# A change to a kernel

A Trainium2 kernel in raw Bass. Each change is traced through the code before it is run; then its result is given, and at the end why.

## The inputs

The reference program's inputs, by name, type and shape:

~~~text
x: float32 [6250, 128]
src: int32 [100000]
dst: int32 [100000]
edge_weight: float32 [100000]
L0_gnn_W_pre: float32 [128, 128]
L0_gnn_b_pre: float32 [128]
L0_gnn_W_conv: float32 [3, 128, 128]
L0_gnn_b_conv: float32 [3, 128]
L0_gnn_W_upd: float32 [3, 256, 128]
L0_gnn_b_upd: float32 [3, 128]
L1_gnn_W1: float32 [128, 128]
L1_gnn_b1: float32 [128]
L1_gnn_WA: float32 [128, 128]
L1_gnn_WB: float32 [4, 128]
L1_gnn_W2: float32 [128, 256]
L1_gnn_b2: float32 [128]
L2_gnn_W1: float32 [257, 128]
L2_gnn_b1: float32 [128]
L2_gnn_W2: float32 [128, 128]
L2_gnn_b2: float32 [128]
L2_gnn_U1: float32 [256, 128]
L2_gnn_c1: float32 [128]
L2_gnn_U2: float32 [128, 128]
L2_gnn_c2: float32 [128]
L3_gnn_W_msg: float32 [128, 128]
L3_gnn_b_msg: float32 [128]
L3_gnn_W_att: float32 [256, 1]
L3_gnn_b_att: float32 [1]
L3_gnn_W_ih: float32 [384, 128]
L3_gnn_b_ih: float32 [384]
L3_gnn_W_hh: float32 [384, 128]
L3_gnn_b_hh: float32 [384]
L3_gnn_gamma: float32 [128]
L3_gnn_beta: float32 [128]
~~~

## The kernel

This version passes the check below. Parts that the changes do not touch are left out, as marked.

~~~python
import concourse.bass as bass
from concourse import mybir
from contextlib import ExitStack
D = 128
N = 6250
E = 100000
P = 128
BLOCKS = -(-N // P)
NP_ = BLOCKS * P
TILES = -(-E // P)
GROUP = 4
RING = 16
SLOTS = -(-(TILES + BLOCKS - 1) // RING) * RING
SJ = -(-(SLOTS + GROUP) // P)
SPAD = SJ * P
# ... lines 16 to 20 left out
LOOPS = SLOTS // RING
CB = 7
CH = CB * P
CHUNKS = BLOCKS // CB
MIX = 4
# ... lines 26 to 28 left out
PARTS = 3
LAYERS = 3
# ... lines 31 to 33 left out
ES = 256
ES_TILES = -(-E // ES)
CHUNK = 2048
CUTS = -(-E // CHUNK) - 1
STRIP = 8
KEYS = BLOCKS * STRIP
STRIPS = (NP_ + CUTS) // STRIP + 1
VB = -(-STRIPS * STRIP // P)
SPB = P // STRIP
VB_COLS = [min(SPB, STRIPS - u * SPB) * STRIP for u in range(VB)]
BODY = 8
BSLOTS = -(-(ES_TILES + STRIPS + 1) // BODY) * BODY
# ... lines 46 to 57 stand in the diff
L1, L2 = 0, 1
PAIRS = VB // 2
# ... lines 60 to 89 left out
UNIT = {unit_: u for u, unit_ in enumerate(UNITS)}
def evacs(u):
    return EVAC[:u + 1].count(EVAC[u])
def gnn(nc, io, out):
    fp32, i32, bf16, fp16 = mybir.dt.float32, mybir.dt.int32, mybir.dt.bfloat16, mybir.dt.float16
    DVE = mybir.EngineType.DVE
    ALU, ACT = mybir.AluOpType, mybir.ActivationFunctionType
    ctx = ExitStack()
    with ctx:
        def sb(name, shape, dt=fp32):
            return ctx.enter_context(nc.sbuf_tensor(name, shape, dt))
        def sem(name):
            return ctx.enter_context(nc.semaphore(name))
        def dram(name, shape, dt=fp32):
            return nc.dram_tensor(name, shape, dt)
        A_d = dram("A_d", [P, A_ROWS, KEYS], fp16)
        plan_d = dram("plan_d", [4 * BPAD], i32)
        tab1 = dram("tab_L1", [NP_, W_L1])
        tab2 = dram("tab_L2", [NP_, D])
        real_d = dram("real_d", [VB, P], bf16)
# ... lines 110 to 114 left out
        pl = sb("planes", [P, 6, NP_])
        chunk = lambda p, c: pl[:, p, c * CH:(c + 1) * CH]
        block_of = lambda p, b: pl[:, p, b * P:(b + 1) * P]
        rg = sb("rg", [P, 2624])
# ... lines 119 to 133 stand in the diff
        matA = sb("matA", [P, len(MATS_A0), D])
        matB = sb("matB", [P, len(MATS_B), D])
        cols = sb("cols", [P, len(COLS)])
# ... lines 137 to 145 left out
        fl = sb("fl", [P, SJ, 2], i32)
        fli = sb("fli", [P, SJ, 2], i32)
        flf = sb("flf", [P, SJ, 2])
# ... lines 149 to 154 stand in the diff
        B = lambda name: matB[:, MATS_B.index(name), :]
        col = lambda name: cols[:, COLS.index(name):COLS.index(name) + 1]
        over_blocks = lambda name, k: brow[:, ROWS.index(name), :].rearrange("p (o d) -> p o d", o=1).broadcast_to([P, k, D])
        ps = ctx.enter_context(nc.psum_tensor("ps", [P, 8, 512], fp32))
        flat = ps[:, :, :].rearrange("p b n -> p (b n)")
        unit = lambda u, n=CH: flat[:, (u % 4) * 1024:(u % 4) * 1024 + n]
        ld_first, ld_cst, ld_x, ld_wA, ld_wB, ld_misc = (sem(f"ld_{n}") for n in ("first", "cst", "x", "wA", "wB", "misc"))
        ld_slots = sem("ld_slots")
        st_slots = sem("st_slots")
        slot_step, slot_values, slot_rows, slot_turned, slot_out = (sem(f"slot_{n}") for n in ("step", "values", "rows", "turned", "out"))
        c_parts, st_c = sem("c_parts"), sem("st_c")
# ... lines 166 to 171 left out
        top = sem("top")
# ... lines 173 to 175 left out
        out_A, out_V = sem("out_A"), sem("out_V")
        normed, normed_by_v = sem("normed"), sem("normed_by_v")
        ld_plan, ld_pairs, st_plan, ld_row = (sem(n) for n in ("ld_plan", "ld_pairs", "st_plan", "ld_row"))
        planned = sem("planned")
        hots_ready, counted, evacuated = sem("hots_ready"), sem("counted"), sem("evacuated")
        src_ready = sem("src_ready")
        strip_out = [sem(f"strip_out{b}") for b in range(BODY)]
        q_top, q_mid, q_low = sem("q_top"), sem("q_mid"), sem("q_low")
        a_in = [sem(f"a_in{b}") for b in range(ABUF)]
        agg_done, agg_summed, agg_top, agg_rest, agg_mid, agg_low = (sem(f"agg_{n}") for n in ("done", "summed", "top", "rest", "mid", "low"))
        agg_half = sem("agg_half")
        new_done, new_out = sem("new_done"), sem("new_out")
        next_done, next_rest = sem("next_done"), sem("next_rest")
        ld_x2 = sem("ld_x2")
        rows2_done, rows2_out = sem("rows2_done"), sem("rows2_out")
        unlooped = sem("unlooped")
# ... lines 192 to 196 left out
        split_step, split_done, folded, agg_out = sem("split_step"), sem("split_done"), sem("folded"), sem("agg_out")
# ... lines 198 to 225 left out
        out_sem = {"A": out_A, "V": out_V}
# ... lines 227 to 240 left out
        rows_view = lambda p, w=D: pl[:, p, :].rearrange("p (b d) -> p b d", d=w)
# ... lines 242 to 248 left out
        got_w, eq, dlr, dlLr = (scaled[:, 2, n * P:(n + 1) * P] for n in range(4))
        wpart = scaled[:, 3, 0:3 * P // 2].bitcast(bf16).rearrange("p (k e) -> p k e", k=PARTS)
# ... lines 251 to 257 stand in the diff
        mean = scaled[:, 0, 0:BLOCKS * MIX].rearrange("p (b m) -> p b m", m=MIX)
        mrest = scaled[:, 1, 0:BLOCKS * MIX].rearrange("p (b m) -> p b m", m=MIX)
        mpart = scaled[:, 2, 0:BLOCKS * PARTS * MIX // 2].bitcast(bf16).rearrange("p (b k m) -> p b k m", k=PARTS, m=MIX)
# ... lines 261 to 277 left out
        got2 = pl[:, 0, 0:BJ * 2 * ES].bitcast(i32).rearrange("p (j c e) -> p j c e", j=BJ, c=2)
        big = [pl[:, 1, 0:BJ * ES], rg[:, 0:BJ * ES], pl[:, 5, 0:BJ * ES], pl[:, 5, BJ * ES:2 * BJ * ES]]
# ... lines 280 to 287 stand in the diff
        no_weights = oh[:, 384:384 + P // 2].bitcast(fp16)
        one_col = oh[:, 448:449].bitcast(bf16)[:, 0:1]
        when = oh[:, 456:456 + 8 * BJ].rearrange("p (n j) -> p n j", j=BJ)
        when_i = oh[:, 540:540 + 8 * BJ].bitcast(i32).rearrange("p (n j) -> p n j", j=BJ)
        plan_i = oh[:, 624:624 + 4 * BJ].bitcast(i32).rearrange("p (j c) -> p j c", c=4)
        tiles_f = oh[:, 672:672 + 3 * BK].rearrange("p (n k) -> p n k", k=BK)
# ... lines 294 to 317 stand in the diff
        c_blk = all_planes[:, 4 * NP_:6 * NP_].bitcast(fp16).rearrange("p (b v k) -> p b v k", b=ABUF, k=BLOCKS)
        c_at = lambda u: (u + ABUF // 2) % ABUF
# ... lines 320 to 325 left out
        ps_rows = lambda u: ps[0:VB_COLS[u], 2 + u % 2, u // 2 % 2 * P:(u // 2 % 2 + 1) * P]
        ps_agg3 = lambda b: ps[:, 4 + b % 2, 0:P]
# ... lines 328 to 339 left out
            return s + (CREDIT + p * SLOTS + 1)
        def added(p, s):
# ... lines 342 to 350 stand in the diff
                blk[0:1, bass.ds(slot, GROUP)], engines=[engine], min_val=0, max_val=NP_ - P,
                skip_runtime_bounds_check_because="the set-up clamps them")[1]
# ... lines 353 to 357 left out
        def _(sp):
# ... lines 359 to 375 left out
            def table(stage, t, plane, w=D):
                both = pl[:, plane:plane + 2, :].rearrange("p a n -> p (a n)")
                for c in range(CHUNKS):
                    await_out(sp, stage, c)
                    sp.dma_start(dram_rows(t)[:, c * CB:(c + 1) * CB, :],
                                 both[:, c * CB * w:(c + 1) * CB * w].rearrange("p (b d) -> p b d", d=w)).then_inc(tab_written, 16)
            def load_rows(it, q):
                sp.wait_ge(run_ready, it * QPL + q + 1)
                s0 = it * RING + q * GROUP
                sp.dma_start(rowbc[:, q], rows_d[:, bass.ds(s0, GROUP), :].rearrange("(o c) g e -> o c (g e)", o=1).broadcast_to([P, 2, GROUP * P])
# ... lines 386 to 420 stand in the diff
            sp.dma_start(blk[0:1, :], blk_d[:].rearrange("(o s) -> o s", o=1)).then_inc(ld_blk, 16)
            for c in range(CHUNKS):
                sp.wait_ge(elem, c + 1)
                sp.dma_start(dram_rows(x_keep)[:, c * CB:(c + 1) * CB, :], rows_view(2)[:, c * CB:(c + 1) * CB, :]).then_inc(x_moved, 16)
# ... lines 425 to 530 left out
        def _(dve):
# ... lines 532 to 602 left out
            dve.tensor_copy(small[:, 3:5, :].rearrange("p c j -> p j c"), unit(UNIT["slot", 0], 2 * SJ).rearrange("p (j c) -> p j c", c=2)).then_inc(out_V, 1)
# ... lines 604 to 652 left out
            def step(ins):
                planned_so_far[0] += 1
                ins.then_inc(planned, 1)
                dve.wait_ge(planned, planned_so_far[0])
# ... lines 657 to 726 left out
            step(dve.tensor_scalar(big_f[3], big_i[2], 1.0, None, ALU.add))
# ... lines 728 to 736 stand in the diff
            dve.tensor_tensor(cbias[:, :], unit(UNIT["fold", 0])[:, LAYERS * D:LAYERS * D + LAYERS],
                              cols[:, COLS.index("u0"):COLS.index("u0") + LAYERS], ALU.add).then_inc(out_V, 1)
            for c in range(CHUNKS + 1):
                if c < CHUNKS:
                    dve.wait_ge(q_top, c + 1)
                    if c >= 2:
                        dve.wait_ge(q_low, c - 1)
                    dve.tensor_tensor(by_block(hb_rest[:, c % 2, :]), by_block(unit(UNIT["q0", c])), q_rows[0][:, c * CB:(c + 1) * CB, 0, :],
                                      ALU.subtract).then_inc(out_V, 1)
                if c >= 1:
# ... lines 747 to 787 stand in the diff
                    dve.wait_ge(ld_x2, 16)
                dve.wait_ge(rows2_done, c + 1)
                dve.tensor_tensor(x, x, by_block(ps_rows2(c)), ALU.add).then_inc(rows2_out, 1)
# ... lines 791 to 827 stand in the diff
                        if chunk_at(u, AT_SCALE) is not None:
# ... lines 829 to 831 left out
            dve.memset(pl[:, 0, :], 0.0).then_inc(elem, 1)
# ... lines 833 to 851 left out
            def mix_step(it, q, more=True):
                one_hots(dlT, q + 1, it * RING + (q + 1) * GROUP).then_inc(sel_ready, 1)
                first = blocks_at(DVE, it * RING + q * GROUP)
                for g in range(GROUP):
# ... lines 856 to 858 left out
                    at = pl[:, 4, bass.ds(first[g], MIX + 1)]
                    dve.tensor_tensor(at, at, ps[:, 2 * (s % 4) + 1, 0:MIX + 1], ALU.add)
                    at = pl[:, 0:MIX, bass.ds(first[g], P)]
# ... lines 862 to 958 left out
            for c in range(CHUNKS + 3):
# ... lines 960 to 963 left out
                if c >= 3:
# ... lines 965 to 967 left out
                    dve.tensor_copy(att[:, k, :], unit(UNIT["t3", c - 3], CH + SIDE * CB)[:, CH:].rearrange("p (b d) -> p b d", d=SIDE)).then_inc(out_V, 1)
            dve.tensor_copy(off_row[:, 0:P], iota)
            dve.tensor_scalar(off_row[:, P:2 * P], iota, float(P), None, ALU.add)
            dve.wait_ge(out_V, evacs(UNIT["t3", CHUNKS - 1]))
# ... lines 972 to 975 left out
            def split(u):
                w = VB_COLS[u]
# ... lines 978 to 991 stand in the diff
                        t = q * TWOS + k
                        if k == 0:
                            for u in (2 * q, 2 * q + 1):
                                dve.wait_ge(c_in[u % ABUF], 16 * (u // ABUF + 1))
# ... lines 996 to 999 left out
                        dve.tensor_tensor(weight[t % 3][:, :, :, 0:n], gate[:, t % 4, :, :, 0:n], c_blk[:, c_at(2 * q):c_at(2 * q) + 2, :, 2 * k:2 * k + n],
                                          ALU.mult).then_inc(weighted, 1)
# ... lines 1002 to 1028 left out
        def _(act):
# ... lines 1030 to 1053 left out
            for c in range(CHUNKS + 1):
                if c < CHUNKS:
                    await_unit(act, "q0", c)
                    act.activation(q_rows[0][:, c * CB:(c + 1) * CB, 0, :], by_block(unit(UNIT["q0", c])), ACT.Copy).then_inc(q_top, 1)
                if c >= 1:
                    await_out(act, "q0", c - 1)
# ... lines 1060 to 1094 stand in the diff
                        if chunk_at(u, AT_NORM) is not None:
                            act.wait_ge(elem, chunk_at(u, AT_NORM) + 1)
# ... lines 1097 to 1219 left out
        def _(pe):
# ... lines 1221 to 1311 left out
            for c in range(CHUNKS):
                rows_of("q0", c, [(2, A("c0"))], lambda: await_out(pe, "pre_T", c))
            await_out(pe, "q0", CHUNKS - 1)
# ... lines 1315 to 1332 stand in the diff
                if j >= 2:
                    pe.wait_ge(slot_out, j - 1)
# ... lines 1335 to 1337 left out
            def turn_rows(c):
                pe.wait_ge(new_out, (LAYERS - 1) * BLOCKS + CB * (c + 1))
                if c >= 2:
                    pe.wait_ge(rows2_out, c - 1)
# ... lines 1342 to 1379 stand in the diff
            pe.wait_ge(agg_rest, LAYERS * VB)
            pe.wait_ge(ld_wB, 16)
# ... lines 1382 to 1389 stand in the diff
                elif name == "G":
                    product(name, c, [(B("WA"), 5)], lambda: await_out(pe, "H", c))
# ... lines 1392 to 1506 left out
            def fold(b):
                pe.wait_ge(split_done, b + 2)
                if b >= 2:
# ... lines 1510 to 1516 stand in the diff
            for q in range(PAIRS + 1):
# ... lines 1518 to 1551 left out
    io = {}
    io["x"] = np.concatenate([g["x"], np.zeros((NP_ - N, D), g["x"].dtype)])
    pad = TPAD * P - E
    i32 = g["dst"].dtype
# ... lines 1556 to 1558 left out
    rows = [src, dst, np.concatenate([far, dst[:-1]]), np.concatenate([dst[1:], far])]
# ... lines 1560 to 1601 left out
    arrays, io = {}, {}
    for name, a in lay_out(inputs).items():
        arrays[f"in_{name}"] = a
        io[name] = nc.dram_tensor(f"in_{name}", a.shape, _mybir.dt.from_np(a.dtype), kind="ExternalInput").ap()
# ... lines 1606 to 1609 left out
~~~

## The check

Each version is built for the chip and then run in the instruction-level simulator with its race detector on. The run must end, and the outputs must be finite and agree with the reference within bounds. A version can fail by a data race, a semaphore race, a deadlock, NaN or inf, wrong values, a read of memory that it has not written, or a refusal by the build. The simulator fills memory that was never written with NaN and refuses most reads of bytes that still belong to an earlier tile. The race detector takes semaphore waits and drains, with what follows from them, as order. Queue order serves between TensorE's matmuls and transposes, except in the row-tile case below; on another engine it does not order a compute instruction's write after an earlier compute instruction's read, whatever the distance. It also counts as data races, when nothing orders them, two engines on one PSUM bank and 32-partition quadrant, reads included; two matmuls from different row tiles of one tiling mode into one bank and quadrant; and two Pool instructions in which different Q7 cores both read or both write the same 16 partitions, the cores being counted from each operand's start partition. A wait on an engine's compute instruction covers its earlier compute instructions. Most reads of SBUF or PSUM bytes last written under another tensor's name are refused, padding included.

## Change 1, to the kernel above

~~~diff
--- before.py
+++ after.py
@@ -46,12 +46,18 @@
 BJ = -(-BSLOTS // P)
 BPAD = BJ * P
 BK = -(-ES_TILES // P)
-BANKS = 8
+BANKS = 4
 DUMMY = VB * SPB
 A_ROWS = DUMMY + BODY
 PLAN = BPAD + 1 + 3 * BJ + 2 * BK + KEYS + VB
 HOTS = 4
 ABUF = 4
+ABLK = 3
+FIRST_AT = 440
+LAST_STEP = FIRST_AT + SPB * (VB + 2) - SPB + 26
+AT_UNLOOP, AT_HOT = (-8, -6), -4
+AT_S0, AT_S1, AT_S2, AT_TOP, AT_REST, AT_MID, AT_LOW = 20, 21, 22, 24, 29, 30, 35
+NEW_LAG, NEW_PE, NEW_ACT, NEXT_PE, NEXT_TOP, NEXT_REST, NEXT_MID, NEXT_LOW = 3, 5, 7, 10, 12, 17, 19, 24
 PLAN_LATER, PLAN_TILES, PLAN_ROWS, PLAN_REAL, PLAN_KEYS, PLAN_LOW = 5, 6, 12, 13, 20, 21
 SLOT_AT, SLOT_STEP, SLOT_TURN, SLOT_OUT = 3, 6, 1, 2
 SLOT_DMAS = 11
@@ -119,15 +125,14 @@
         ring = rg[:, 0:RING * W_L1].rearrange("p (r w) -> p r w", w=W_L1)
         onehot = sb("onehot", [P, 2, GROUP, P])
         scaled = sb("scaled", [P, 4, MIX * P])
-        idxT = sb("idxT", [P, SPAD], i32)
-        dlT = sb("dlT", [P, SPAD])
+        tabs = sb("tabs", [P, 3 * SPAD])
+        idxT, dlT, dlLT = tabs[:, 0:SPAD].bitcast(i32), tabs[:, SPAD:2 * SPAD], tabs[:, 2 * SPAD:3 * SPAD]
         firsts = sb("firsts", [P, 2, CUTS])
         firsts_i = sb("firsts_i", [P, CUTS], i32)
         vrel = sb("vrel", [P, VB])
         real_row = sb("real_row", [P, ABUF, P], bf16)
         att = sb("att", [P, BLOCKS, SIDE])
         cbias = sb("cbias", [P, LAYERS])
-        dlLT = sb("dlLT", [P, SPAD])
         blk = sb("blk", [1, SPAD], i32)
         cst = sb("cst", [P, 2 * P])
         slot_id = sb("slot_id", [P, SJ])
@@ -149,6 +154,7 @@
         nt = sb("nt", [P, SJ, 2])
         tsi = sb("tsi", [P, SJ], i32)
         bsi = sb("bsi", [P, SJ], i32)
+        agg_room = sb("agg_room", [P, 6 * P])
         ident, iota = cst[:, 0:P], cst[:, P:2 * P]
         A = lambda name: matA[:, MATS_A0.index(name), :]
         A3 = lambda name: matA[:, MATS_A3.index(name), :]
@@ -251,7 +257,7 @@
         rr = scaled[:, 3, 3 * P // 2:5 * P // 2].bitcast(bf16).rearrange("p (c e) -> p c e", c=2)
         rest = scaled[:, 3, 3 * P:4 * P]
         slots_of = lambda t, j: t[:, j * P:(j + 1) * P]
-        ps_slots = lambda j: ps[:, 6 + j % 2, 0:3 * P]
+        ps_slots = lambda j: ps[:, j % 2, 0:3 * P]
         upper, ones = (pl[:, 4, 4 * SPAD + k * P:4 * SPAD + (k + 1) * P] for k in range(2))
         cw = dlT[0:1, 0:2 * D].rearrange("p (c d) -> p c d", c=2)
         cpart = dlT[0:1, 2 * D:4 * D].bitcast(bf16).rearrange("p (c d) -> p c d", c=4)[:, 0:3, :]
@@ -280,8 +286,9 @@
         big_f = [b.rearrange("p (j e) -> p j e", j=BJ) for b in big]
         big_i = [b.bitcast(i32).rearrange("p (j e) -> p j e", j=BJ) for b in big]
         under = pl[:, 1, 0:VB * CUTS].rearrange("p (u k) -> p u k", u=VB)
-        colT = pl[:, 0, 0:4 * BPAD].rearrange("p (w h s) -> p w h s", w=2, h=2)
-        steps = pl[0:1, 5, 0:4 * BPAD].bitcast(i32)
+        keys_flat = tabs[:, 0:2 * BPAD]
+        keyT = keys_flat.rearrange("p (h s) -> p h s", h=2)
+        steps = pl[0:1, 5, NP_ - 4 * BPAD:NP_].bitcast(i32).rearrange("p (s c) -> p s c", c=4)
         oh = onehot[:, :, :, :].rearrange("p a g n -> p (a g n)")
         key_row = oh[:, 0:KEYS // 2].bitcast(fp16)
         off_row = oh[:, 256:256 + P].bitcast(bf16)
@@ -294,24 +301,34 @@
         tiles_i = oh[:, 688:688 + 2 * BK].bitcast(i32).rearrange("p (n k) -> p n k", k=BK)
         key_hot = rg[:, 0:HOTS * KEYS].bitcast(fp16).rearrange("p (b h n) -> p b h n", b=HOTS, h=2)
         src_hot = rg[:, HOTS * KEYS:HOTS * (KEYS + 2 * P)].bitcast(fp16).rearrange("p (b n t) -> p b n t", b=2, t=2 * HOTS)
-        count_up = pl[:, 1, 2600:2600 + HOTS * P].bitcast(fp16).rearrange("p (n t) -> p n t", t=2 * HOTS)
-        src_val = pl[:, 1, 3200:3200 + BPAD].bitcast(fp16).rearrange("p (h s) -> p h s", h=2)
+        count_up = pl[:, 1, 4480:4480 + HOTS * P].bitcast(fp16).rearrange("p (n t) -> p n t", t=2 * HOTS)
+        src_flat = pl[:, 1, 3200:3200 + BPAD].bitcast(fp16)
+        src_val = src_flat.rearrange("p (h s) -> p h s", h=2)
         strips = scaled[:, :, :].rearrange("p a n -> p (a n)")[:, 0:BODY * KEYS // 2].bitcast(fp16).rearrange("p (b n) -> p b n", b=BODY)
         all_planes = pl[:, :, :].rearrange("p a n -> p (a n)")
         q_rows = [all_planes[:, 3 * NP_ + at:3 * NP_ + at + 3 * NP_ // 2].bitcast(bf16).rearrange("p (b t n) -> p b t n", t=PARTS, n=P) for at in (0, 3 * NP_ // 2)]
         by_block = lambda t: t.rearrange("p (b n) -> p b n", n=P)
-        a_blk = [pl[:, b // 2, (b % 2) * (NP_ // 2):(b % 2 + 1) * (NP_ // 2)].bitcast(fp16).rearrange("p (v k) -> p v k", k=BLOCKS)
-                 for b in range(ABUF)]
-        agg_parts = rg[:, 0:4 * 3 * P // 2].bitcast(bf16).rearrange("p (b k n) -> p b k n", b=4, k=3)
-        real_hot = rg[:, 768:768 + 4 * P].bitcast(bf16).rearrange("p (b n) -> p b n", b=4)
-        agg_left = rg[:, 1280:1280 + 2 * P].rearrange("p (b n) -> p b n", b=2)
-        next_left = rg[:, 1536:1536 + 2 * P].rearrange("p (b n) -> p b n", b=2)
-        agg_sum = rg[:, 1792:1792 + 2 * 2 * P].rearrange("p (b k n) -> p b k n", b=2, k=2)
-        ps_agg = lambda u: ps[0:VB_COLS[u], u % 2, 0:PARTS * P]
-        ps_part = lambda u, t: ps[0:VB_COLS[u], u % 2, t * P:(t + 1) * P]
-        ps_new = lambda b: ps[:, 2 + b % 2, 0:P]
-        ps_next = lambda b: ps[:, 4 + b % 2, 0:P]
-        ps_rows2 = lambda c: flat[:, (2 + c % 2) * 1024:(2 + c % 2) * 1024 + CH]
+        a_blk = [all_planes[:, b * (NP_ // 2):(b + 1) * (NP_ // 2)].bitcast(fp16).rearrange("p (v k) -> p v k", k=BLOCKS) for b in range(ABLK)]
+        agg_parts = pl[:, 1, 4992:4992 + 4 * 3 * P // 2].bitcast(bf16).rearrange("p (b k n) -> p b k n", b=4, k=3)
+        real_hot = pl[:, 1, 5760:5760 + 4 * P].bitcast(bf16).rearrange("p (b n) -> p b n", b=4)
+        agg_left = agg_room[:, 4 * P:6 * P].rearrange("p (b n) -> p b n", b=2)
+        next_left = oh[:, 768:768 + 2 * P].rearrange("p (b n) -> p b n", b=2)
+        agg_sum = agg_room[:, 0:4 * P].rearrange("p (b k n) -> p b k n", b=2, k=2)
+        ps_agg = lambda u: ps[0:VB_COLS[u], 4 + u % 2, 0:PARTS * P]
+        ps_part = lambda u, t: ps[0:VB_COLS[u], 4 + u % 2, t * P:(t + 1) * P]
+        ps_new = lambda b: ps[:, 6, b % 2 * P:(b % 2 + 1) * P]
+        ps_next = lambda b: ps[:, 7, b % 2 * P:(b % 2 + 1) * P]
+        ps_rows2 = lambda c: flat[:, c % 2 * 1024:c % 2 * 1024 + CH]
+        agg_parts3 = rg[:, 0:4 * 3 * P // 2].bitcast(bf16).rearrange("p (b k n) -> p b k n", b=4, k=3)
+        real_hot3 = rg[:, 768:768 + 4 * P].bitcast(bf16).rearrange("p (b n) -> p b n", b=4)
+        agg_left3 = rg[:, 1280:1280 + 2 * P].rearrange("p (b n) -> p b n", b=2)
+        def strips_in(u):
+            return min((u + 1) * SPB + ES_TILES, BSLOTS - 1)
+        def load_at(u):
+            return strips_in(u) + BODY
+        def dense_at(step, offset):
+            d = step - FIRST_AT - offset
+            return d // SPB if d >= 0 and d % SPB == 0 else None
         def chunk_at(u, step):
             return (u - step) // CB if u >= step and (u - step) % CB == 0 else None
         realT = oh[0:VB, 704:704 + P // 2].bitcast(bf16)
@@ -342,9 +359,9 @@
             return s + (CREDIT + p * (SLOTS + 1) + 2)
         def selected(p, q):
             return q + (p * (QUADS + 1) - (1 if p > L2 else 0) + 1)
-        def steps_at(engine, at, n, top):
+        def steps_at(engine, slot, n, first, last, top):
             return nc.values_load_multi_w_load_instructions(
-                steps[0:1, bass.ds(at, n)], engines=[engine], min_val=0, max_val=top,
+                steps[0:1, slot:slot + n, first:last + 1], engines=[engine], min_val=0, max_val=top,
                 skip_runtime_bounds_check_because="the set-up takes banks modulo their number, and rows from the strips and the dummies")[1]
         def blocks_at(engine, slot):
             return nc.values_load_multi_w_load_instructions(
@@ -386,35 +403,38 @@
                              ).then_inc(rows_in[q], 16)
                 sp.dma_start(w9[0:9, q, :], w_d[:, bass.ds(s0, GROUP), :].rearrange("k g e -> k (g e)")).then_inc(rows_in[q], 16)
             sp.wait_ge(planned, PLAN_ROWS)
-            for at, n, cut in ((0, 2, slice(0, 2)), (2 * BPAD, 1, slice(2, 3)), (3 * BPAD, 1, slice(3, 4))):
-                sp.dma_start(plan_d[at:at + n * BPAD].rearrange("(j q c) -> q j c", q=P, c=n), plan_i[:, :, cut],
-                             allow_slow_non_contiguous=True).then_inc(st_plan, 16)
-            sp.wait_ge(st_plan, 48)
+            sp.dma_start(plan_d[:].rearrange("(j q c) -> q j c", q=P, c=4), plan_i[:, :, :], allow_slow_non_contiguous=True).then_inc(st_plan, 16)
+            sp.wait_ge(st_plan, 16)
             await_unit(sp, "t_keys", 4)
-            sp.dma_start(steps, plan_d[:].rearrange("(o s) -> o s", o=1)).then_inc(ld_row, 16)
+            sp.dma_start(steps, plan_d[:].rearrange("(o s c) -> o s c", o=1, c=4)).then_inc(ld_row, 16)
             await_out(sp, "t_real", 0)
             sp.dma_start(real_d[:, :], realT).then_inc(st_plan, 16)
+            def load_block(n):
+                u = n % VB
+                k = VB_COLS[u] // STRIP
+                if n < VB:
+                    for t in range(strips_in(u) - BODY + 1, strips_in(u) + 1):
+                        sp.wait_ge(strip_out[t % BODY], 16 * (t // BODY + 2))
+                if n >= ABLK:
+                    sp.wait_ge(agg_done, n - ABLK + 1)
+                if n == 2 * VB + ABUF:
+                    sp.dma_start(rows_view(5), io["x"].rearrange("(b p) d -> p b d", p=P)).then_inc(ld_x2, 16)
+                sp.dma_start(real_row[:, n % ABLK, :], real_d[u:u + 1, :].broadcast_to([P, P])).then_inc(a_in[n % ABLK], 16)
+                sp.dma_start(a_blk[n % ABLK][:, 0:VB_COLS[u]].rearrange("p (g r) k -> p g (r k)", r=STRIP), A_d[:, u * SPB:u * SPB + k, :]).then_inc(a_in[n % ABLK], 16)
             sp.wait_ge(ld_row, 16)
+            sp.wait_ge(st_plan, 32)
+            loaded = 0
             for s in range(BSLOTS):
                 b = s % BODY
                 if b == 0:
-                    rows = steps_at(mybir.EngineType.SP, 3 * BPAD + s, BODY, A_ROWS - 1)
+                    rows = steps_at(mybir.EngineType.SP, s, BODY, 3, 3, A_ROWS - 1)
                 sp.wait_ge(evacuated, BANKS + s + 1)
                 sp.dma_start(A_d[:, bass.ds(rows[b], 1), :], strips[:, b:b + 1, :]).then_inc(strip_out[b], 16)
-            for b in range(BODY):
-                sp.wait_ge(strip_out[b], 16 * (BSLOTS // BODY + 1))
-            sp.wait_ge(st_plan, 64)
-            sp.wait_ge(hots_ready, BSLOTS)
-            sp.wait_ge(src_ready, BSLOTS // HOTS)
-            for n in range(LAYERS * VB):
-                u = n % VB
-                k = VB_COLS[u] // STRIP
-                if n >= ABUF:
-                    sp.wait_ge(agg_done, n - ABUF + 1)
-                if n == 2 * VB + ABUF:
-                    sp.dma_start(rows_view(5), io["x"].rearrange("(b p) d -> p b d", p=P)).then_inc(ld_x2, 16)
-                sp.dma_start(real_row[:, n % ABUF, :], real_d[u:u + 1, :].broadcast_to([P, P])).then_inc(a_in[n % ABUF], 16)
-                sp.dma_start(a_blk[n % ABUF][:, 0:VB_COLS[u]].rearrange("p (g r) k -> p g (r k)", r=STRIP), A_d[:, u * SPB:u * SPB + k, :]).then_inc(a_in[n % ABUF], 16)
+                if loaded < VB and s == load_at(loaded):
+                    load_block(loaded)
+                    loaded += 1
+            for n in range(loaded, LAYERS * VB):
+                load_block(n)
             sp.wait_ge(slot_out, SJ)
             sp.dma_start(blk_d[:].rearrange("(j q) -> q j", q=P), bsi[:, :], allow_slow_non_contiguous=True).then_inc(st_blk, 16)
             sp.wait_ge(st_blk, 16)
@@ -728,9 +748,14 @@
             assert planned_so_far[0] == PLAN_LOW
             await_unit(dve, "t_real", 0)
             dve.tensor_copy(realT, unit(UNIT["t_real", 0], P)[0:VB]).then_inc(out_V, 1)
+            dve.wait_ge(st_c, 16)
             for k in range(5):
                 await_unit(dve, "t_keys", k)
-                dve.tensor_copy(colT.rearrange("p w h s -> p (w h s)")[:, k * 1024:(k + 1) * 1024], unit(UNIT["t_keys", k], 1024)).then_inc(out_V, 1)
+                for a, z, to, at in ((0, 2 * BPAD, keys_flat, 0), (2 * BPAD, 4 * BPAD, src_flat, 2 * BPAD)):
+                    a, z = max(a, k * 1024), min(z, (k + 1) * 1024)
+                    if a < z:
+                        last = dve.tensor_copy(to[:, a - at:z - at], unit(UNIT["t_keys", k], 1024)[:, a - k * 1024:z - k * 1024])
+                last.then_inc(out_V, 1)
             dve.wait_ge(out_V, evacs(UNIT["t_keys", 4]))
             await_unit(dve, "fold", 0)
             dve.tensor_copy(matA[:, 1:1 + LAYERS, :], unit(UNIT["fold", 0])[:, 0:LAYERS * D].rearrange("p (l d) -> p l d", d=D))
@@ -747,41 +772,92 @@
                     cut = slice((c - 1) * CB, c * CB)
                     dve.wait_ge(q_mid, c)
                     dve.tensor_tensor(q_rows[0][:, cut, 2, :], by_block(hb_rest[:, (c - 1) % 2, :]), q_rows[0][:, cut, 1, :], ALU.subtract).then_inc(q_low, 1)
-            for h in range(2):
-                last = dve.tensor_copy(src_val[:, h, :], colT[:, 1, h, :])
-            step(last)
             step(dve.tensor_copy(count_up, key_row[:, 0:P].rearrange("p (n o) -> p n o", o=1).broadcast_to([P, P, 2 * HOTS])))
-            for s in range(BSLOTS):
-                if s % HOTS == 0:
-                    dve.wait_ge(counted, BANKS + max(s - HOTS, 0))
-                    vals = src_val[:, :, s:s + HOTS].rearrange("p (o h) s -> p o h s", o=1).broadcast_to([P, P, 2, HOTS])
-                    dve.tensor_tensor(src_hot[:, s // HOTS % 2].rearrange("p n (h s) -> p n h s", h=2), count_up.rearrange("p n (h s) -> p n h s", h=2),
-                                      vals, ALU.is_equal).then_inc(src_ready, 1)
-                dve.wait_ge(counted, BANKS + s + 1 - HOTS)
-                for h in range(2):
-                    last = dve.tensor_scalar(key_hot[:, s % HOTS, h, :], key_row, colT[:, 0, h, s:s + 1], None, ALU.is_equal)
-                last.then_inc(hots_ready, 1)
-            dve.wait_ge(counted, BANKS + BSLOTS)
-            def unloop(n):
-                u, b = n % VB, n % ABUF
+            def unloop(n, j):
+                u, b = n % VB, n % ABLK
                 w = VB_COLS[u]
-                dve.wait_ge(a_in[b], 32 * (n // ABUF + 1))
-                for j in range(2):
-                    if 0 <= u - 1 + j < BLOCKS:
-                        at = a_blk[b][:, 0:w, u - 1 + j]
-                        last = dve.scalar_tensor_tensor(at, real_row[:, b, 0:w], slot_id[:, j:j + 1], at, ALU.not_equal, ALU.mult)
+                dve.wait_ge(a_in[b], 32 * (n // ABLK + 1))
+                if 0 <= u - 1 + j < BLOCKS:
+                    at = a_blk[b][:, 0:w, u - 1 + j]
+                    return dve.scalar_tensor_tensor(at, real_row[:, b, 0:w], slot_id[:, j:j + 1], at, ALU.not_equal, ALU.mult)
+            def unloop_both(n):
+                last = [ins for ins in (unloop(n, 0), unloop(n, 1)) if ins is not None][-1]
                 last.then_inc(unlooped, 1)
-            for n in range(2):
-                unloop(n)
-            def next_low(l, b):
+            def hot(n):
+                u = n % VB
+                if n >= 4:
+                    dve.wait_ge(new_done, n // VB * BLOCKS + max(u - 3, 0))
+                dve.tensor_scalar(real_hot[:, u % 4, :], off_row, vrel[:, u:u + 1], None, ALU.is_equal)
+            def sum_0(n):
+                u = n % VB
+                w = VB_COLS[u]
+                dve.wait_ge(agg_done, n + 1)
+                if n >= 2:
+                    dve.wait_ge(agg_top, n - 1)
+                dve.tensor_copy(agg_sum[0:w, u % 2, 0, :], ps_part(u, 0)).then_inc(agg_half, 1)
+            def sum_1(n):
+                u = n % VB
+                w = VB_COLS[u]
+                dve.wait_ge(agg_half, 2 * n + 1)
+                dve.tensor_tensor(agg_sum[0:w, u % 2, 1, :], agg_sum[0:w, u % 2, 0, :], ps_part(u, 1), ALU.add).then_inc(agg_half, 1)
+            def sum_2(n):
+                u = n % VB
+                w = VB_COLS[u]
+                dve.wait_ge(agg_half, 2 * n + 2)
+                dve.tensor_tensor(agg_sum[0:w, u % 2, 0, :], agg_sum[0:w, u % 2, 1, :], ps_part(u, 2), ALU.add).then_inc(agg_summed, 1)
+            def rest_of(n):
+                u = n % VB
+                w = VB_COLS[u]
+                dve.wait_ge(agg_top, n + 1)
+                if n >= 2:
+                    dve.wait_ge(agg_mid, n - 1)
+                dve.tensor_tensor(agg_left[0:w, u % 2, :], agg_sum[0:w, u % 2, 0, :], agg_parts[0:w, u % 4, 0, :], ALU.subtract).then_inc(agg_rest, 1)
+            def low_of(n):
+                u = n % VB
+                w = VB_COLS[u]
+                dve.wait_ge(agg_mid, n + 1)
+                dve.tensor_tensor(agg_parts[0:w, u % 4, 2, :], agg_left[0:w, u % 2, :], agg_parts[0:w, u % 4, 1, :], ALU.subtract).then_inc(agg_low, 1)
+            def next_rest_of(l, b):
                 n = l * BLOCKS + b
-                to = q_rows[(l + 1) % 2][:, b]
                 dve.wait_ge(q_top, CHUNKS + n + 1)
                 if n >= 2:
                     dve.wait_ge(q_mid, CHUNKS + n - 1)
-                dve.tensor_tensor(next_left[:, b % 2, :], ps_next(b), to[:, 0, :], ALU.subtract).then_inc(next_rest, 1)
+                dve.tensor_tensor(next_left[:, b % 2, :], ps_next(b), q_rows[(l + 1) % 2][:, b, 0, :], ALU.subtract).then_inc(next_rest, 1)
+            def next_low_of(l, b):
+                n = l * BLOCKS + b
+                to = q_rows[(l + 1) % 2][:, b]
                 dve.wait_ge(q_mid, CHUNKS + n + 1)
                 dve.tensor_tensor(to[:, 2, :], next_left[:, b % 2, :], to[:, 1, :], ALU.subtract).then_inc(q_low, 1)
+            for s in range(LAST_STEP):
+                if s < BSLOTS:
+                    if s % HOTS == 0:
+                        dve.wait_ge(counted, BANKS + max(s - HOTS, 0))
+                        vals = src_val[:, :, s:s + HOTS].rearrange("p (o h) s -> p o h s", o=1).broadcast_to([P, P, 2, HOTS])
+                        dve.tensor_tensor(src_hot[:, s // HOTS % 2].rearrange("p n (h s) -> p n h s", h=2), count_up.rearrange("p n (h s) -> p n h s", h=2),
+                                          vals, ALU.is_equal).then_inc(src_ready, 1)
+                    dve.wait_ge(counted, BANKS + s + 1 - HOTS)
+                    for h in range(2):
+                        last = dve.tensor_scalar(key_hot[:, s % HOTS, h, :], key_row, keyT[:, h, s:s + 1], None, ALU.is_equal)
+                    last.then_inc(hots_ready, 1)
+                for j in range(2):
+                    u = dense_at(s + SPB, AT_UNLOOP[j] + SPB)
+                    if u is not None and u < VB + 2:
+                        cut = unloop(u, j)
+                        if cut is not None and (j == 1 or u % VB == BLOCKS):
+                            cut.then_inc(unlooped, 1)
+                u = dense_at(s + SPB, AT_HOT + SPB)
+                if u is not None and u < VB:
+                    hot(u)
+                for offset, stage in ((AT_S0, sum_0), (AT_S1, sum_1), (AT_S2, sum_2), (AT_REST, rest_of), (AT_LOW, low_of)):
+                    u = dense_at(s, offset)
+                    if u is not None and u < VB:
+                        stage(u)
+                u = dense_at(s, NEXT_REST + SPB * NEW_LAG)
+                if u is not None and u < BLOCKS:
+                    next_rest_of(0, u)
+                u = dense_at(s, NEXT_LOW + SPB * NEW_LAG)
+                if u is not None and u < BLOCKS:
+                    next_low_of(0, u)
             def sum_rows(c):
                 x = rows_view(5)[:, c * CB:(c + 1) * CB, :]
                 if c == 0:
@@ -791,37 +867,27 @@
                 dve.wait_ge(rows2_out, c + 1)
                 statistics(1, 5, c)
                 bias_x(5, 2, "o1", c).then_inc(elem, 1)
-            for l in range(LAYERS):
+            for l in range(1, LAYERS):
                 for u in range(VB + 2):
-                    n, w = l * VB + u, VB_COLS[min(u, VB - 1)]
-                    if l == 0:
+                    n = l * VB + u
+                    if l == 1:
                         for j in range(SJ):
                             if u == SLOT_AT + j * SLOT_STEP:
                                 slots_in(j)
                             if u == SLOT_AT + j * SLOT_STEP + SLOT_OUT:
                                 slots_out(j)
                     if u < VB:
-                        if n >= 4:
-                            dve.wait_ge(new_done, l * BLOCKS + max(u - 3, 0))
-                        dve.tensor_scalar(real_hot[:, u % 4, :], off_row, vrel[:, u:u + 1], None, ALU.is_equal)
+                        hot(n)
+                        sum_0(n)
+                        sum_1(n)
+                        sum_2(n)
                         if n + 2 < LAYERS * VB:
-                            unloop(n + 2)
-                        dve.wait_ge(agg_done, n + 1)
-                        if n >= 2:
-                            dve.wait_ge(agg_top, n - 1)
-                        dve.tensor_copy(agg_sum[0:w, u % 2, 0, :], ps_part(u, 0)).then_inc(agg_half, 1)
-                        dve.wait_ge(agg_half, 2 * n + 1)
-                        dve.tensor_tensor(agg_sum[0:w, u % 2, 1, :], agg_sum[0:w, u % 2, 0, :], ps_part(u, 1), ALU.add).then_inc(agg_half, 1)
-                        dve.wait_ge(agg_half, 2 * n + 2)
-                        dve.tensor_tensor(agg_sum[0:w, u % 2, 0, :], agg_sum[0:w, u % 2, 1, :], ps_part(u, 2), ALU.add).then_inc(agg_summed, 1)
-                        dve.wait_ge(agg_top, n + 1)
-                        if n >= 2:
-                            dve.wait_ge(agg_mid, n - 1)
-                        dve.tensor_tensor(agg_left[0:w, u % 2, :], agg_sum[0:w, u % 2, 0, :], agg_parts[0:w, u % 4, 0, :], ALU.subtract).then_inc(agg_rest, 1)
-                        dve.wait_ge(agg_mid, n + 1)
-                        dve.tensor_tensor(agg_parts[0:w, u % 4, 2, :], agg_left[0:w, u % 2, :], agg_parts[0:w, u % 4, 1, :], ALU.subtract).then_inc(agg_low, 1)
+                            unloop_both(n + 2)
+                        rest_of(n)
+                        low_of(n)
                     if l < LAYERS - 1 and u >= 3:
-                        next_low(l, u - 3)
+                        next_rest_of(l, u - 3)
+                        next_low_of(l, u - 3)
                     if l == LAYERS - 1:
                         if chunk_at(u, AT_SUM) is not None:
                             sum_rows(chunk_at(u, AT_SUM))
@@ -978,14 +1044,14 @@
                 dve.wait_ge(turned, u // 2 + 1)
                 if u >= 4:
                     dve.wait_ge(folded, u - 3)
-                dve.tensor_scalar(real_hot[:, u % 4, :], off_row, vrel[:, u:u + 1], None, ALU.is_equal)
-                dve.tensor_copy(agg_parts[0:w, u % 4, 0, :], ps_rows(u)).then_inc(split_step, 1)
+                dve.tensor_scalar(real_hot3[:, u % 4, :], off_row, vrel[:, u:u + 1], None, ALU.is_equal)
+                dve.tensor_copy(agg_parts3[0:w, u % 4, 0, :], ps_rows(u)).then_inc(split_step, 1)
                 dve.wait_ge(split_step, 3 * u + 1)
-                dve.tensor_tensor(agg_left[0:w, u % 2, :], ps_rows(u), agg_parts[0:w, u % 4, 0, :], ALU.subtract).then_inc(split_step, 1)
+                dve.tensor_tensor(agg_left3[0:w, u % 2, :], ps_rows(u), agg_parts3[0:w, u % 4, 0, :], ALU.subtract).then_inc(split_step, 1)
                 dve.wait_ge(split_step, 3 * u + 2)
-                dve.tensor_copy(agg_parts[0:w, u % 4, 1, :], agg_left[0:w, u % 2, :]).then_inc(split_step, 1)
+                dve.tensor_copy(agg_parts3[0:w, u % 4, 1, :], agg_left3[0:w, u % 2, :]).then_inc(split_step, 1)
                 dve.wait_ge(split_step, 3 * u + 3)
-                dve.tensor_tensor(agg_parts[0:w, u % 4, 2, :], agg_left[0:w, u % 2, :], agg_parts[0:w, u % 4, 1, :], ALU.subtract).then_inc(split_done, 1)
+                dve.tensor_tensor(agg_parts3[0:w, u % 4, 2, :], agg_left3[0:w, u % 2, :], agg_parts3[0:w, u % 4, 1, :], ALU.subtract).then_inc(split_done, 1)
             for q in range(PAIRS + 1):
                 for k in range(TWOS if q < PAIRS else AT_SPLIT[1] + 1):
                     if q < PAIRS:
@@ -1060,35 +1126,58 @@
                     act.activation(q_rows[0][:, (c - 1) * CB:c * CB, 1, :], by_block(hb_rest[:, (c - 1) % 2, :]), ACT.Copy).then_inc(q_mid, 1)
             act.wait_ge(q_low, CHUNKS)
             act.wait_ge(ld_row, 16)
-            for s in range(BSLOTS):
-                b = s % BODY
-                if b == 0:
-                    banks = steps_at(mybir.EngineType.Activation, 2 * BPAD + s, BODY, (BANKS - 1) * 512)
-                act.wait_ge(counted, BANKS + s)
-                act.wait_ge(strip_out[b], 16 * (s // BODY + 1))
-                act.activation(strips[:, b, :], flat[:, bass.ds(banks[b], KEYS)], ACT.Copy).then_inc(evacuated, 1)
+            def top_of(n):
+                u = n % VB
+                w = VB_COLS[u]
+                act.wait_ge(agg_summed, n + 1)
+                if n >= 4:
+                    act.wait_ge(new_done, n // VB * BLOCKS + max(u - 3, 0))
+                act.activation(agg_parts[0:w, u % 4, 0, :], agg_sum[0:w, u % 2, 0, :], ACT.Copy).then_inc(agg_top, 1)
+            def mid_of(n):
+                u = n % VB
+                w = VB_COLS[u]
+                act.wait_ge(agg_rest, n + 1)
+                act.activation(agg_parts[0:w, u % 4, 1, :], agg_left[0:w, u % 2, :], ACT.Copy).then_inc(agg_mid, 1)
+            def new_of(l, b):
+                act.wait_ge(new_done, l * BLOCKS + b + 1)
+                act.activation(block_of(2, b), ps_new(b), ACT.Relu, bias=cbias[:, l:l + 1]).then_inc(new_out, 1)
             def next_top(l, b):
                 n = l * BLOCKS + b
-                to = q_rows[(l + 1) % 2][:, b]
                 act.wait_ge(next_done, n + 1)
-                act.activation(to[:, 0, :], ps_next(b), ACT.Copy).then_inc(q_top, 1)
+                act.activation(q_rows[(l + 1) % 2][:, b, 0, :], ps_next(b), ACT.Copy).then_inc(q_top, 1)
+            def next_mid(l, b):
+                n = l * BLOCKS + b
                 act.wait_ge(next_rest, n + 1)
-                act.activation(to[:, 1, :], next_left[:, b % 2, :], ACT.Copy).then_inc(q_mid, 1)
-            for l in range(LAYERS):
+                act.activation(q_rows[(l + 1) % 2][:, b, 1, :], next_left[:, b % 2, :], ACT.Copy).then_inc(q_mid, 1)
+            for s in range(LAST_STEP):
+                if s < BSLOTS:
+                    b = s % BODY
+                    if b == 0:
+                        banks = steps_at(mybir.EngineType.Activation, s, BODY, 2, 2, (BANKS - 1) * 512)
+                    act.wait_ge(counted, BANKS + s)
+                    act.wait_ge(strip_out[b], 16 * (s // BODY + 1))
+                    act.activation(strips[:, b, :], flat[:, bass.ds(banks[b], KEYS)], ACT.Copy).then_inc(evacuated, 1)
+                u = dense_at(s, AT_TOP)
+                if u is not None and u < VB:
+                    top_of(u)
+                u = dense_at(s, AT_MID)
+                if u is not None and u < VB:
+                    mid_of(u)
+                for offset, stage in ((NEW_ACT, new_of), (NEXT_TOP, next_top), (NEXT_MID, next_mid)):
+                    u = dense_at(s, offset + SPB * NEW_LAG)
+                    if u is not None and u < BLOCKS:
+                        stage(0, u)
+            for l in range(1, LAYERS):
                 for u in range(VB + 2):
-                    n, w = l * VB + u, VB_COLS[min(u, VB - 1)]
+                    n = l * VB + u
                     if u < VB:
-                        act.wait_ge(agg_summed, n + 1)
-                        if n >= 4:
-                            act.wait_ge(new_done, l * BLOCKS + max(u - 3, 0))
-                        act.activation(agg_parts[0:w, u % 4, 0, :], agg_sum[0:w, u % 2, 0, :], ACT.Copy).then_inc(agg_top, 1)
-                        act.wait_ge(agg_rest, n + 1)
-                        act.activation(agg_parts[0:w, u % 4, 1, :], agg_left[0:w, u % 2, :], ACT.Copy).then_inc(agg_mid, 1)
+                        top_of(n)
+                        mid_of(n)
                     if 2 <= u < BLOCKS + 2:
-                        act.wait_ge(new_done, l * BLOCKS + u - 1)
-                        act.activation(block_of(2, u - 2), ps_new(u - 2), ACT.Relu, bias=cbias[:, l:l + 1]).then_inc(new_out, 1)
+                        new_of(l, u - 2)
                     if l < LAYERS - 1 and u >= 3:
                         next_top(l, u - 3)
+                        next_mid(l, u - 3)
                     if l == LAYERS - 1:
                         if chunk_at(u, AT_ROOT) is not None:
                             root(1, chunk_at(u, AT_ROOT))
@@ -1315,18 +1404,57 @@
             pe.matmul(ps[:, 0, 0:KEYS], no_weights, key_row, start=True, stop=True)
             pe.matmul(ps[:, BANKS - 1, 0:KEYS], no_weights, key_row, start=True, stop=True).then_inc(counted, BANKS)
             pe.wait_ge(ld_row, 16)
-            for s in range(BSLOTS):
-                b = s % (BODY // 2)
-                if b == 0:
-                    banks = steps_at(mybir.EngineType.PE, 2 * s, BODY, (BANKS - 1) * 512)
-                pe.wait_ge(evacuated, s + BANKS - 5)
-                pe.matmul(flat[:, bass.ds(banks[2 * b], 1)], no_weights, key_row[:, 0:1], start=True, stop=True, skip_group_check=True)
-                pe.wait_ge(src_ready, s // HOTS + 1)
-                pe.wait_ge(hots_ready, s + 1)
-                for k in range(2):
-                    last = pe.matmul(flat[:, bass.ds(banks[2 * b + 1], KEYS)], src_hot[:, s // HOTS % 2, :, k * HOTS + s % HOTS], key_hot[:, s % HOTS, k, :],
-                                     start=False, stop=True, skip_group_check=True)
-                last.then_inc(counted, 1)
+            def block_products(n, first, end):
+                u = n % VB
+                w = VB_COLS[u]
+                if first == 0:
+                    pe.wait_ge(unlooped, n + 1)
+                    if n >= 2:
+                        pe.wait_ge(agg_summed, n - 1)
+                for k in range(first, end):
+                    last = pe.matmul(ps_agg(u), a_blk[n % ABLK][:, 0:w, k], q_rows[n // VB % 2][:, k].rearrange("p t n -> p (t n)"),
+                                     start=(k == 0), stop=(k == BLOCKS - 1))
+                if end == BLOCKS:
+                    last.then_inc(agg_done, 1)
+            def new_product(l, b):
+                pe.wait_ge(agg_low, l * VB + b + 2)
+                if l * BLOCKS + b >= 2:
+                    pe.wait_ge(new_out, l * BLOCKS + max(b - 1, 0))
+                pe.matmul(ps_new(b), A(f"s{l}"), block_of(2, b), start=True, stop=False)
+                for v, at in ((b, P), (b + 1, 0)):
+                    for t in range(PARTS):
+                        last = pe.matmul(ps_new(b), agg_parts[0:VB_COLS[v], v % 4, t, :], real_hot[0:VB_COLS[v], v % 4, at:at + P],
+                                         start=False, stop=(at == 0 and t == PARTS - 1))
+                last.then_inc(new_done, 1)
+            def next_product(l, b):
+                pe.wait_ge(new_out, l * BLOCKS + b + 1)
+                if l * BLOCKS + b >= 2:
+                    pe.wait_ge(next_rest, l * BLOCKS + max(b - 1, 0))
+                pe.matmul(ps_next(b), block_of(2, b), A(f"c{l + 1}"), start=True, stop=True).then_inc(next_done, 1)
+            for s in range(LAST_STEP):
+                if s < BSLOTS:
+                    b = s % (BODY // 2)
+                    if b == 0:
+                        banks = steps_at(mybir.EngineType.PE, s, BODY // 2, 0, 1, (BANKS - 1) * 512)
+                    pe.wait_ge(evacuated, s + BANKS - 1)
+                    pe.matmul(flat[:, bass.ds(banks[2 * b], 1)], no_weights, key_row[:, 0:1], start=True, stop=True, skip_group_check=True)
+                    pe.wait_ge(src_ready, s // HOTS + 1)
+                    pe.wait_ge(hots_ready, s + 1)
+                    for k in range(2):
+                        last = pe.matmul(flat[:, bass.ds(banks[2 * b + 1], KEYS)], src_hot[:, s // HOTS % 2, :, k * HOTS + s % HOTS], key_hot[:, s % HOTS, k, :],
+                                         start=False, stop=True, skip_group_check=True)
+                    last.then_inc(counted, 1)
+                if s == FIRST_AT:
+                    pe.wait_ge(q_low, CHUNKS)
+                u, i = divmod(s - FIRST_AT, SPB)
+                if 0 <= u < VB:
+                    block_products(u, BLOCKS * i // SPB, BLOCKS * (i + 1) // SPB)
+                b = dense_at(s, NEW_PE + SPB * NEW_LAG)
+                if b is not None and b < BLOCKS:
+                    new_product(0, b)
+                b = dense_at(s, NEXT_PE + SPB * NEW_LAG)
+                if b is not None and b < BLOCKS:
+                    next_product(0, b)
             pe.wait_ge(evacuated, BANKS + BSLOTS)
             def slots_turn(j):
                 pe.wait_ge(slot_values, j + 1)
@@ -1342,38 +1470,17 @@
                 for k in range(CB):
                     last = pe.transpose(ps_rows2(c)[:, k * P:(k + 1) * P], block_of(2, c * CB + k), ident)
                 last.then_inc(rows2_done, 1)
-            for l in range(LAYERS):
+            for l in range(1, LAYERS):
                 pe.wait_ge(q_low, CHUNKS + l * BLOCKS)
                 for u in range(VB + 2):
-                    n = l * VB + u
-                    if l == 0 and u >= SLOT_AT + SLOT_TURN and (u - SLOT_AT - SLOT_TURN) % SLOT_STEP == 0 and u < SLOT_AT + SLOT_TURN + SLOT_STEP * SJ:
+                    if l == 1 and u >= SLOT_AT + SLOT_TURN and (u - SLOT_AT - SLOT_TURN) % SLOT_STEP == 0 and u < SLOT_AT + SLOT_TURN + SLOT_STEP * SJ:
                         slots_turn((u - SLOT_AT - SLOT_TURN) // SLOT_STEP)
                     if u < VB:
-                        w = VB_COLS[u]
-                        pe.wait_ge(unlooped, n + 1)
-                        if n >= 2:
-                            pe.wait_ge(agg_summed, n - 1)
-                        for k in range(BLOCKS):
-                            last = pe.matmul(ps_agg(u), a_blk[n % ABUF][:, 0:w, k], q_rows[l % 2][:, k].rearrange("p t n -> p (t n)"),
-                                             start=(k == 0), stop=(k == BLOCKS - 1))
-                        last.then_inc(agg_done, 1)
+                        block_products(l * VB + u, 0, BLOCKS)
                     if 2 <= u < BLOCKS + 2:
-                        b = u - 2
-                        pe.wait_ge(agg_low, l * VB + b + 2)
-                        if l * BLOCKS + b >= 2:
-                            pe.wait_ge(new_out, l * BLOCKS + max(b - 1, 0))
-                        pe.matmul(ps_new(b), A(f"s{l}"), block_of(2, b), start=True, stop=False)
-                        for v, at in ((b, P), (b + 1, 0)):
-                            for t in range(PARTS):
-                                last = pe.matmul(ps_new(b), agg_parts[0:VB_COLS[v], v % 4, t, :], real_hot[0:VB_COLS[v], v % 4, at:at + P],
-                                                 start=False, stop=(at == 0 and t == PARTS - 1))
-                        last.then_inc(new_done, 1)
+                        new_product(l, u - 2)
                     if l < LAYERS - 1 and u >= 3:
-                        b = u - 3
-                        pe.wait_ge(new_out, l * BLOCKS + b + 1)
-                        if l * BLOCKS + b >= 2:
-                            pe.wait_ge(next_rest, l * BLOCKS + max(b - 1, 0))
-                        pe.matmul(ps_next(b), block_of(2, b), A(f"c{l + 1}"), start=True, stop=True).then_inc(next_done, 1)
+                        next_product(l, u - 3)
                     if l == LAYERS - 1 and chunk_at(u, AT_ROWS) is not None:
                         turn_rows(chunk_at(u, AT_ROWS))
             turn_rows(CHUNKS - 1)
@@ -1382,8 +1489,10 @@
             pe.wait_ge(ld_misc, 80)
             for name, c in in_steps(L1_IN):
                 if name == "ln1":
-                    if UNIT[name, c] % 4 == 2 + (CHUNKS - 1) % 2:
+                    if UNIT[name, c] % 4 == (CHUNKS - 1) % 2:
                         pe.wait_ge(rows2_out, CHUNKS)
+                    elif UNIT[name, c] % 4 < 2:
+                        pe.wait_ge(rows2_out, CHUNKS - 1)
                     transposed(name, c, 5, lambda: pe.wait_ge(normed, CHUNKS + c + 1))
                 elif name == "H":
                     product(name, c, [(B("W1"), 4)], lambda: await_out(pe, "ln1", c))
@@ -1510,7 +1619,7 @@
                     pe.wait_ge(agg_out, b - 1)
                 for v, at in ((b, P), (b + 1, 0)):
                     for t in range(PARTS):
-                        last = pe.matmul(ps_agg3(b), agg_parts[0:VB_COLS[v], v % 4, t, :], real_hot[0:VB_COLS[v], v % 4, at:at + P],
+                        last = pe.matmul(ps_agg3(b), agg_parts3[0:VB_COLS[v], v % 4, t, :], real_hot3[0:VB_COLS[v], v % 4, at:at + P],
                                          start=(at == P and t == 0), stop=(at == 0 and t == PARTS - 1))
                 last.then_inc(folded, 1)
             att_of(0)
~~~

### Trace

**Step 1. Hunks in order.**
- Constants: `BANKS` 8→4, `ABLK = 3`, `FIRST_AT = 440`, step offsets.
- `idxT`, `dlT`, `dlLT` become slices of one tensor `tabs`; new `agg_room`.
- `ps_slots` moves to banks 0 and 1.
- `keyT`/`src_flat` replace `colT`; `steps` becomes `(s c)` in plane 5.
- `agg_parts`, `real_hot` go to plane 1, where `count_up` moves to 4480; `next_left` to `oh`. `ps_agg` is in banks 4 and 5, `ps_new` in bank 6, `ps_next` in bank 7, `ps_rows2` in banks 0 to 3. New `agg_parts3` and its like in `rg`.
- `steps_at` slices two dims; SP stores the plan in one DMA and interleaves `load_block`.
- DVE, ACT and PE merge counting with layer 0 by step; layers 1 and 2 call helpers; slot work moves to `l == 1`.
- Last hunks: waits for units on `rows2_out`, and the `3` names.

**Step 2. Numbers.** BLOCKS 49, NP_ 6272, KEYS 392, STRIPS 791, VB 50, SPB 16, BSLOTS 1184, BPAD 1280, SPAD 896. LAST_STEP = 440 + 832 − 16 + 26 = 1282.

**Step 3. Do the new views collide?** `keys_flat` needs 2560 of `tabs`' 2688 words. In plane 1: `a_blk[2]` 0..3136, `src_flat` 3200..4480, `count_up` 4480..4992, `agg_parts` 4992..5760, `real_hot` 5760..6272. These are disjoint. `next_left` takes `oh` 768..1024, after `realT` at 704..768. `dve.wait_ge(st_c, 16)` comes before the key copies overwrite `cpart`. `src_flat` is read only after `dve.wait_ge(out_V, evacs(UNIT["t_keys", 4]))`.

**Step 4. Does layer 0 overwrite `steps` before it is used?** Block b of `q_rows[1]` covers slots up to 48b − 1024 and is written from step 500 + 16b. At b = 22 that is slot 32 at step 852; at b = 42, slot 992 at step 1172. Block 46 reaches slot 1184, when SP's last load must be over. PE runs `next_product(0, 46)` at step 1234, after it waited at 1224 for `unlooped` 50, which follows SP's load of block 49, issued after all SP's step reads. That overlay holds.

**Step 5. Four count banks.** PE's `pe.wait_ge(evacuated, s + BANKS - 1)` lets slots s and s+1 run beside ACT's evacuation s. If bank k is being evacuated, and a slot clears the bank after the one it accumulates into (as the old slack of six slots over eight banks implies), those slots use k+1 to k+3. Four banks suffice. The plan arithmetic is left out.

**Step 6. Deadlock in the merged loop?** Block u is loaded at SP step 415 + 16u and unlooped at DVE 432 and 434 + 16u. PE starts it at 440 + 16u and ends at 455 + 16u; the sums are at 460 to 462, top 464, rest 469, mid 470, low 475. `new_product(b)` is at 493 + 16b, after `low_of(b + 1)` at 491 + 16b. ACT's `new_of` is at 495, PE's `next_product` 498, top 500, rest 505, mid 507, low 512. Each of these waits points to an earlier step. SP's `agg_done` u − 2 comes from PE step 407 + 16u. The last, `next_low_of(0, 48)`, is at 1280 < 1282. Block 48 loads inside the loop at 1183, block 49 after it. `unlooped` still rises once per block: block 49 has only j = 0, caught by `u % VB == BLOCKS`. No cycle.

**Step 7. One bank for both halves of `ps_new`, layer 0.** Before, `ps_new(b)` alternated banks 2 and 3. Now it is `ps[:, 6, b % 2 * P:...]`: same bank, all quadrants. PE's write of b must therefore follow ACT's read of b − 1, but its own wait is `pe.wait_ge(new_out, l * BLOCKS + max(b - 1, 0))`, which covers only block b − 2. In layer 0 something else supplies the order: `next_product(0, b - 1)` at step 482 + 16b waits for `new_out` b, before `new_product(0, b)` at 493 + 16b. Layer 0 closes for `ps_new`. For `ps_next`, `new_product(0, b)` waits for `agg_low` b + 2, from DVE step 491 + 16b, after `next_rest_of(0, b - 1)` at 489 + 16b. It closes too.

**Step 8. The same banks in layer 1.** PE's iteration u runs `block_products`, `new_product(l, u - 2)`, then `next_product(l, u - 3)`. Take `new_product(1, 1)`, at u = 3. Does any earlier wait cover ACT's `new_of(1, 0)`?
- Its own `new_out` wait is 49 + max(0, 0) = 49: layer 0 only.
- `agg_low` 50 + 1 + 2 = 53 comes from `low_of(52)`, which needs ACT's `mid_of(52)`. ACT at u = 2 issues `top_of(52)`, `mid_of(52)`, and only then `new_of(1, 0)`.
- `block_products(53)` waits for `unlooped` 54 and `agg_summed` 52, both from DVE work at or before u = 1.
- `next_product(1, 0)`, whose wait is `new_out` 50, comes after `new_product(1, 1)` at u = 3.
- Slot work: `slots_turn(0)` is at u = 4, too late.

So ACT's Relu read of bank 6, columns 0..127, and PE's matmuls into bank 6, columns 128..255, have no order. Middle trip, b = 20: PE at u = 22 has waited for `new_out` 49 + 19 and, at u = 21 in `next_product(1, 18)`, again 49 + 19. Block 19's read needs 49 + 20. It is open there too.

**Step 9. Bank 7 in layer 1.** `next_product(1, b)` waits for `next_rest` 49 + b − 1, hence block b − 2, and `new_out` of block b. ACT issues `new_of(b)` before `next_top(b - 1)` in iteration b + 2, and DVE issues `low_of` before `next_rest_of(b - 1)` there. PE's write of half b is unordered with both reads of half b − 1. This is the same fault.

**Step 10. Do disjoint columns excuse it?** The Trainium skill's PSUM page says that two engines collide by bank and quadrant whatever columns they touch, so guarding by address is not enough.

**Step 11. Other places.** `ps_agg` still alternates banks 4 and 5. With three A buffers, `agg_done` n − 2 guards reuse, and the x reload at n = 104 has seen `agg_done` 102, past layer 1's 100. The strided operand of `steps_at` cannot be judged from the printed lines.

**Step 12. Weighing.** The waits for `ps_new` and `ps_next` still allow two blocks in flight, which needed two banks; both halves now share one. The merged layer 0 happens to order them; layers 1 and 2 do not. The forecast is a PSUM bank race between PE and ACT on bank 6 early in layer 1, with bank 7 next. A refusal of the strided step load is a lesser possibility.

Verdict before the run: it fails with a data race (chance of passing: 6 in 100).

### Result

The version failed with a data race.

~~~text
PsumBankConflict: PSUM bank conflict (core 0): PE WRITE(ps) and the earlier Activation READ(ps) both use PSUM bank 6, partitions 0-31, and nothing orders them: the earlier instruction is Activation instruction #1522 and engine PE is only synchronized with Activation instructions through #1521.
Prior Instruction I-40463 : ACT Activation wait:S[new_done]>=50 out=[dt.float32@planes_set+12544:[[37632, 128], [1, 128]]] in=[dt.float32@ps_set+3072:[[4096, 128], [1, 128]], dt.float32@cbias_set+1:[[3, 128], [1, 1]], 1, 0] func=ActivationFunctionType.Relu  update:S[new_out]++1
Current Instruction I-69364 :  PE Matmult wait:S[new_out]>=49 out=[dt.float32@ps_set+3200:[[4096, 128], [1, 128]]] in=[dt.float32@planes_set+12672:[[37632, 128], [1, 128]], dt.float32@matA_set+1024:[[1280, 128], [1, 128]]] start_tensor_calc=True stop_tensor_calc=False tile_size=(128, 128) tile_position=(0, 0) 
~~~

## Trying a fix

Step 8 found this fault. Activation #1522, waiting `new_done` 50, is `new_of(1, 0)` reading bank 6; PE's write, waiting `new_out` 49, is `new_product(1, 1)`. The shared-bank `ps_new` line set it off. Both waits, including Step 9's bank 7 one, must cover every earlier block.

~~~diff
--- before.py
+++ after.py
@@ -1419,6 +1419,6 @@
             def new_product(l, b):
                 pe.wait_ge(agg_low, l * VB + b + 2)
-                if l * BLOCKS + b >= 2:
-                    pe.wait_ge(new_out, l * BLOCKS + max(b - 1, 0))
+                if l * BLOCKS + b >= 1:
+                    pe.wait_ge(new_out, l * BLOCKS + b)
                 pe.matmul(ps_new(b), A(f"s{l}"), block_of(2, b), start=True, stop=False)
                 for v, at in ((b, P), (b + 1, 0)):
@@ -1429,6 +1429,6 @@
             def next_product(l, b):
                 pe.wait_ge(new_out, l * BLOCKS + b + 1)
-                if l * BLOCKS + b >= 2:
-                    pe.wait_ge(next_rest, l * BLOCKS + max(b - 1, 0))
+                if l * BLOCKS + b >= 1:
+                    pe.wait_ge(next_rest, l * BLOCKS + b)
                 pe.matmul(ps_next(b), block_of(2, b), A(f"c{l + 1}"), start=True, stop=True).then_inc(next_done, 1)
             for s in range(LAST_STEP):
~~~

PE now writes bank 6 only after ACT's last read, and bank 7 only after DVE's subtraction, which itself follows ACT's `q_top` copy; the next ACT copy follows PE's write. Deadlock looks excluded: `agg_low` already requires ACT through `mid_of(b + 1)`, directly before `new_of(b - 1)`, and `next_rest_of(b - 1)` directly follows `low_of(b + 2)`. The main risk is a hidden second fault in layer 2, the moved slot work or the left-out later stages. Chance of passing: 73 in 100.

The patched version passed the check.

The pass confirms the two stronger waits together; the bank 7 wait had no run of its own, and the patched version was not run on a chip. The patch cures the fault. It gives up only the overlap of a write with the preceding block's reads in the same bank, and the packing stays. The forecast's "directly before" and "directly follows" hold in layer 1's plain loop (for b = 48 there is no `low_of(b + 2)`), not in merged layer 0, where `new_of(0, b - 1)` precedes `mid_of(b + 1)`. The printed lines show no further place to mend.

## Why change 1 failed

The deciding rule is the checker's bank-and-quadrant rule. The Trainium skill's PSUM page states it for the chip too: disjoint columns still collide, with wrong reads and an error, so a chip would be harmed whenever the two accesses overlap in time (not run).

The passing kernel used `ps[:, 2 + b % 2, 0:P]`, and `4 + b % 2` for `ps_next`. Neighbouring blocks lay in different banks, so a wait two blocks back was enough.

The trace in hindsight. The forecast was right. Step 8 decided it, and Step 10's rule about columns is confirmed.

Step 12 overreaches for bank 7. After naming both tensors it says "layers 1 and 2 do not", but `next_product` runs only under `if l < LAYERS - 1`, so layer 2 never writes `ps_next`.

Step 9's second fault stood in the code; the first run stopped before showing it, and the patched version removes it with its `next_rest` wait. Step 5 rested on a plan that is left out. The patched version has the same overlays and differs only in stronger waits, so its pass settles, for the patched version under the check, the doubts on banks, overlays, deadlock and the strided step load.

To carry over. When alternating PSUM tiles are packed from two banks into one, recount each writer's wait on the readers. In every loop that calls the writer, that wait, or another order already in force, must cover the immediately preceding block where the two share a quadrant. A merged layer may supply the order by accident where the plain layers do not.
